# A change to a kernel

A Trainium2 kernel in Tile. Each change is traced through the code before it is run; then its result is given, and at the end why.

## The inputs

From the reference program:

~~~python
kernel_name = 'mk_adaln_attn_ffn_d2_seqx_r4_6bc801'
~~~

The reference program's inputs, by name, type and shape:

~~~text
x: float32 [2, 1024, 256]
itok_B_0_6: int32 [2]
itok_B_0_7: int32 [2]
itok_Sx32_0_1023: int32 [1024, 32]
condB_uprev: float32 [2]
itok_B_0_8: int32 [2]
mask_SxS_bk0: bool [1024, 1024]
mask_Sx32_bk1: bool [1024, 32]
L0_cond_down_w: float32 [8, 256, 128]
L0_cond_down_b: float32 [8, 128]
L0_cond_up_w: float32 [8, 128, 256]
L0_cond_up_b: float32 [8, 256]
L0_cond_ln_g: float32 [8, 256]
L0_cond_ln_b: float32 [8, 256]
L0_attn_key: float32 [4, 256, 256]
L0_attn_value: float32 [4, 256, 256]
L0_attn_time_maa_x: float32 [256]
L0_attn_time_maa_w: float32 [256]
L0_attn_time_maa_k: float32 [256]
L0_attn_time_maa_v: float32 [256]
L0_attn_time_maa_r: float32 [256]
L0_attn_time_maa_w1: float32 [256, 128]
L0_attn_time_maa_w2: float32 [4, 32, 256]
L0_attn_time_decay: float32 [256]
L0_attn_time_decay_w1: float32 [256, 64]
L0_attn_time_decay_w2: float32 [64, 256]
L0_attn_time_faaaa: float32 [4, 64]
L0_attn_W_r: float32 [256, 256]
L0_attn_W_k: float32 [256, 256]
L0_attn_W_v: float32 [256, 256]
L0_attn_W_o: float32 [256, 256]
L0_attn_ln_w: float32 [256]
L0_attn_ln_b: float32 [256]
L0_cond2_W1: float32 [256, 1024]
L0_cond2_b1: float32 [1024]
L0_cond2_W2: float32 [1024, 192]
L0_cond2_b2: float32 [192]
L0_cond2_We: float32 [8, 1024, 64]
L0_cond2_be: float32 [8, 64]
L0_ffn_Wg: float32 [256, 8]
L0_ffn_W1: float32 [8, 256, 1024]
L0_ffn_b1: float32 [8, 1024]
L0_ffn_W2: float32 [8, 1024, 256]
L0_ffn_b2: float32 [8, 256]
L1_cond_Wq: float32 [256, 256]
L1_cond_bq: float32 [256]
L1_cond_Wk: float32 [256, 256]
L1_cond_bk: float32 [256]
L1_cond_Wv: float32 [256, 256]
L1_cond_bv: float32 [256]
L1_cond_Wo: float32 [256, 256]
L1_cond_bo: float32 [256]
L1_attn_Wq: float32 [256, 16, 64]
L1_attn_Wk: float32 [256, 16, 64]
L1_attn_Wv: float32 [256, 16, 64]
L1_attn_Wo: float32 [16, 64, 256]
L1_cond2_W1: float32 [10, 256, 64]
L1_cond2_b1: float32 [10, 64]
L1_cond2_W2: float32 [10, 64, 256]
L1_cond2_b2: float32 [10, 256]
L1_cond2_gamma: float32 [10, 256]
L1_cond2_beta: float32 [10, 256]
L1_ffn_W_r: float32 [256, 256]
L1_ffn_W_k: float32 [256, 256]
L1_ffn_W_v: float32 [256, 256]
L1_ffn_mu_r: float32 [256]
L1_ffn_mu_k: float32 [256]
~~~

## The kernel

This version passes the check below. Parts that the changes do not touch are left out, as marked.

~~~python
from contextlib import ExitStack
import concourse.bass as bass
import concourse.tile as tile
from concourse import mybir
from concourse.ap import dram_disjoint_views
from concourse.masks import make_identity
from concourse._compat import with_exitstack
F32 = mybir.dt.float32
I32 = mybir.dt.int32
U8 = mybir.dt.uint8
AF = mybir.ActivationFunctionType
ALU = mybir.AluOpType
AX = mybir.AxisListType
PSUM = bass.MemoryType.PSUM
DRAM = bass.MemoryType.DRAM
P = 128
B = 2
S = 1024
T = B * S
C = 256
CK = 512
NCK = T // CK
NBLK = T // P
E = 8
CAP = 512
NSLOT = E * CAP
NEAR = 256
BIG = 1.0e30
ROW = C + 16
VEC_W = dict(
# ... lines 31 to 33 left out
VEC_AT = {}
# ... lines 35 to 38 left out
NVEC = _at
def cols(widths):
    at, out = 0, {}
    for n, w in widths:
        out[n] = (at, at + w)
        at += w
    return out, at
WA, NWA = cols([("w1", 256), ("r", 512), ("k", 512), ("v", 512), ("o", 512), ("dw1", 256), ("w2", 256), ("dw2", 256)])
W1C, NW1C = cols([("q", 512), ("k", 512), ("v", 512), ("o", 512)])
W1A, NW1A = cols([("q", 2048), ("k", 2048), ("v", 2048), ("o", 2048)])
WF, NWF = cols([("r", 512), ("k", 512), ("v", 512), ("g", 16)])
D0, ND0 = cols([("wd", 256), ("wu", 256), ("bd", 1), ("bu", 2), ("g", 2), ("b", 2)])
D2, ND2 = cols([("w1", 256), ("w2", 256), ("b1", 1), ("b2", 2), ("g", 2), ("b", 2)])
def tiles(tc, **how):
    return tc.tile_pool(reuse_waits="tile", **how)
class Ctx:
    def vec(self, name, i=0, n=1):
        a, _ = VEC_AT[name]
        return self.vecs[:, a + i : a + i + n]
def staggered(items, *steps):
    for i in range(len(items) + len(steps) - 1):
        for j, step in enumerate(steps):
            if 0 <= i - j < len(items):
                step(items[i - j])
def part(t, table, name, c=None):
    a, b = table[name]
    v = t[:, a:b]
    return v if c is None else v.rearrange("p (c n) -> p c n", c=c)
def setup(k, ctx):
    nc, tc, ins = k.nc, k.tc, k.ins
    cp = ctx.enter_context(tiles(tc, name="const", bufs=1))
    k.vecs = cp.tile([P, NVEC], F32, name="vecs")
    nc.sync.dma_start(out=k.vecs, in_=ins["vecs"])
    k.ident = cp.tile([P, P], F32, name="ident")
    make_identity(nc, k.ident)
    k.avg = cp.tile([P, P], F32, name="avg")
    nc.vector.memset(k.avg, 1.0 / C)
    k.sel64 = cp.tile([P, 2], F32, name="sel64")
# ... lines 77 to 79 left out
    k.ones = cp.tile([P, P], F32, name="ones")
    nc.vector.memset(k.ones, 1.0)
    k.eps = {}
    for n, e in (("ln", 1e-5), ("gn", 0.00064)):
        k.eps[n] = cp.tile([P, 1], F32, name=f"eps_{n}")
        nc.vector.memset(k.eps[n], e)
def load_adapter0(k, pool):
    nc, ins = k.nc, k.ins
    k.d0 = []
    for b in range(B):
        i = nc.sync.value_load(ins["ids"][0:1, b : b + 1], min_val=0, max_val=7)
        t = pool.tile([P, ND0], F32, name=f"d0_{b}")
        nc.sync.dma_start(out=t, in_=ins["d0"][bass.ds(i, 1)].rearrange("o p f -> p (o f)"))
        k.d0.append(t)
def load_attn0(k, pool, raw):
    k.wa = pool.tile([P, NWA], F32, name="wa")
    k.nc.sync.dma_start(out=k.wa, in_=k.ins["wa"])
    lvl = raw.tile([P, 6, P // 4], U8, name="lvl")
    k.nc.sync.dma_start(out=lvl, in_=k.ins["lvl"])
    k.lvl = pool.tile([P, 6, 2 * S // P, P // 4], U8, name="lvls")
    k.nc.gpsimd.tensor_copy(k.lvl, lvl.unsqueeze(2).to_broadcast([P, 6, 2 * S // P, P // 4]))
def load_cond2_0(k, pool):
    nc, ins = k.nc, k.ins
    k.c2w1 = pool.tile([P, 2, 1024], F32, name="c2w1")
    nc.sync.dma_start(out=k.c2w1, in_=ins["c2w1"])
    k.c2w2, k.c2b2 = [], []
    for b in range(B):
        i = nc.sync.value_load(ins["ids"][0:1, 2 + b : 3 + b], min_val=0, max_val=7)
        w = pool.tile([P, 8, C], F32, name=f"c2w2_{b}")
        nc.sync.dma_start(out=w[:, :, 0:192], in_=ins["c2w2"])
        nc.sync.dma_start(out=w[:, :, 192:256], in_=ins["c2we"][bass.ds(i, 1)].rearrange("o p k f -> p (o k) f"))
        v = pool.tile([P, 2], F32, name=f"c2b2_{b}")
# ... lines 112 to 116 left out
def load_late(k, pool):
    nc, ins = k.nc, k.ins
    k.wf = pool.tile([P, NWF], F32, name="wf")
    nc.sync.dma_start(out=k.wf, in_=ins["wf"])
    k.d2 = []
    for b in range(B):
        i = nc.sync.value_load(ins["ids"][0:1, 4 + b : 5 + b], min_val=0, max_val=9)
        t = pool.tile([P, ND2], F32, name=f"d2_{b}")
        nc.sync.dma_start(out=t, in_=ins["d2"][bass.ds(i, 1)].rearrange("o p f -> p (o f)"))
        k.d2.append(t)
def centre_weights(k, sp, pp, packed, table, n_wu, n_bu):
    nc = k.nc
    for t in packed:
        wu, bu = (part(t, table, n) for n in (n_wu, n_bu))
        m = sp.tile([P, 2], F32, name="cwm")
        nc.vector.reduce_sum(m[:, 0:1], wu, axis=AX.X)
        nc.vector.tensor_scalar_mul(m[:, 0:1], m[:, 0:1], 1.0 / C)
        nc.vector.tensor_scalar(wu, wu, m[:, 0:1], None, ALU.subtract)
        pb = pp.tile([P, CK], F32, name="nv")
        for c in range(2):
            nc.tensor.matmul(pb[:, 0:1], lhsT=k.avg, rhs=bu[:, c : c + 1], start=c == 0, stop=c == 1)
        nc.vector.tensor_copy(m[:, 1:2], pb[:, 0:1])
        nc.vector.tensor_scalar(bu, bu, m[:, 1:2], None, ALU.subtract)
def inverse_root(k, sp, var, eps):
    std = sp.tile(list(var.shape), F32, name="nstd")
    k.nc.scalar.activation(std, var, AF.Sqrt, bias=k.eps[eps])
    rs = sp.tile(list(var.shape), F32, name="nrs")
    k.nc.vector.reciprocal(rs, std)
    return rs
def adapter_steps(k, sp, pp, x, ch, dst, tables, names, hid):
    nc = k.nc
    packed, table = tables
    n_wd, n_wu, n_bd, n_bu = names
    b, t0 = ch // 2, ch * CK
    ts = slice(t0, t0 + CK)
    nb = CK // P
    wd = part(packed[b], table, n_wd, 2)
    wu, bd, bu, g, bb = (part(packed[b], table, n) for n in (n_wu, n_bd, n_bu, "g", "b"))
    both = sp.tile([P, CK], F32, name="both")
    nc.gpsimd.tensor_add(both, x[:, 0, ts], x[:, 1, ts])
    pz = pp.tile([P, CK], F32, name="ad", bufs=2)
    for c in range(2):
        nc.tensor.matmul(pz, lhsT=wd[:, c, :], rhs=x[:, c, ts], start=c == 0, stop=c == 1)
    z = sp.tile([P, CK], F32, name="z")
    nc.scalar.activation(z, pz, AF.Relu, bias=bd)
    pm = pp.tile([P, CK], F32, name="ad", bufs=2)
    nc.tensor.matmul(pm, lhsT=k.avg, rhs=both, start=True, stop=True)
    y = sp.tile([P, 2, CK], F32, name="y")
    for c in range(2):
        nc.vector.tensor_sub(y[:, c, :], x[:, c, ts], pm)
    yield
    py = [pp.tile([P, CK], F32, name="ad", bufs=2) for c in range(2)]
    for c in range(2):
        hs = slice(0, hid) if hid == P else slice(c * hid, (c + 1) * hid)
        nc.tensor.matmul(py[c], lhsT=wu[hs, c * P : (c + 1) * P], rhs=z[hs], start=True, stop=True)
    for c in range(2):
        nc.vector.scalar_tensor_tensor(y[:, c, :], py[c], bu[:, c : c + 1], y[:, c, :], ALU.add, ALU.add)
    sq = sp.tile([P, 2, CK], F32, name="nsq")
    nc.scalar.activation(sq, y, AF.Square)
    both = sp.tile([P, CK], F32, name="both")
    nc.gpsimd.tensor_add(both, sq[:, 0, :], sq[:, 1, :])
    yield
    pv = pp.tile([P, nb], F32, name="nv")
    for j in range(nb):
        nc.tensor.matmul(
            pv[:, j : j + 1], lhsT=both[:, j * P : (j + 1) * P], rhs=k.avg[:, 0:1], start=True, stop=True
        )
    rs = inverse_root(k, sp, pv, "ln")
    yield
    pb = pp.tile([P, CK], F32, name="ad", bufs=2)
    for j in range(nb):
        nc.tensor.matmul(
            pb[:, j * P : (j + 1) * P], lhsT=rs[:, j : j + 1].to_broadcast([P, P]), rhs=k.ident, start=True, stop=True
        )
    for c in range(2):
        t = sp.tile([P, CK], F32, name="t")
        nc.vector.scalar_tensor_tensor(t, y[:, c, :], g[:, c : c + 1], pb, ALU.mult, ALU.mult)
        nc.scalar.activation(dst[:, c, :], t, AF.Identity, bias=bb[:, c : c + 1])
    yield
def adapted(k, sp, pp, x, it, tables, names, hid):
    q = it["q"] = sp.tile([P, 2, CK + 1], F32, name="q", bufs=2)
    if it["ch"] % 2:
        k.nc.vector.tensor_copy(q[:, :, 0:1], it["prev"]["q"][:, :, CK : CK + 1])
    else:
        k.nc.vector.memset(q[:, :, 0:1], 0.0)
    yield from adapter_steps(k, sp, pp, x, it["ch"], q[:, :, 1:], tables, names, hid)
def together(order, **steps):
    for i in order:
        if i in steps:
            next(steps[i])
def tmix_in(k, x, r, kk, w, v):
    nc, tc = k.nc, k.tc
    wa = k.wa
    w1 = part(wa, WA, "w1", 2)
    W = {n: part(wa, WA, n, 2) for n in "rkv"}
    dw1 = part(wa, WA, "dw1", 2)
    w2 = part(wa, WA, "w2")
    dw2 = part(wa, WA, "dw2")
    with (
        tiles(tc, name="mxs", bufs=1) as sp,
        tiles(tc, name="adp", bufs=1, space=PSUM) as ap,
        tiles(tc, name="mxp", bufs=1, space=PSUM) as pp,
    ):
        centre_weights(k, sp, ap, k.d0, D0, "wu", "bu")
        def bank(i, shape=(P, CK)):
            return pp.tile(list(shape), F32, name=f"f{i}")
        def adapt(it):
            return adapted(k, sp, ap, x, it, (k.d0, D0), ("wd", "wu", "bd", "bu"), P)
        def mix(it):
            cur = it["q"][:, :, 1:]
            xx = sp.tile([P, 2, CK], F32, name="xx", bufs=2)
            nc.vector.tensor_sub(xx, it["q"][:, :, 0:CK], cur)
            xm = sp.tile([P, 2, CK], F32, name="xm")
            for c in range(2):
                nc.vector.scalar_tensor_tensor(
                    xm[:, c, :], xx[:, c, :], k.vec("maa_x", c), cur[:, c, :], ALU.mult, ALU.add
                )
            pm = ap.tile([P, CK], F32, name="pa")
            for c in range(2):
                nc.tensor.matmul(pm, lhsT=w1[:, c, :], rhs=xm[:, c, :], start=c == 0, stop=c == 1)
            m = sp.tile([P, CK], F32, name="m")
            nc.scalar.activation(m, pm, AF.Tanh)
            mixed = it["mixed"] = {n: sp.tile([P, 2, CK], F32, name=f"x{n}", bufs=2) for n in "wkvr"}
            yield
            for c in range(2):
                pf = [bank(f) for f in range(4)]
                for f in range(4):
                    fs = slice(f * 32, f * 32 + 32)
                    nc.tensor.matmul(pf[f], lhsT=w2[fs, c * P : (c + 1) * P], rhs=m[fs, :], start=True, stop=True)
                for f, n in enumerate("wkvr"):
                    t = mixed[n][:, c, :]
                    nc.vector.scalar_tensor_tensor(t, pf[f], k.vec(f"maa_{n}", c), xx[:, c, :], ALU.add, ALU.mult)
                    nc.gpsimd.tensor_add(t, t, cur[:, c, :])
                yield
        def project(it):
            b, l0 = it["ch"] // 2, (it["ch"] % 2) * CK
            mixed = it["mixed"]
            pd = bank(0)
            for c in range(2):
                nc.tensor.matmul(pd, lhsT=dw1[:, c, :], rhs=mixed["w"][:, c, :], start=c == 0, stop=c == 1)
            dd = sp.tile([P, CK], F32, name="dd")
            nc.scalar.activation(dd, pd, AF.Tanh)
            yield
# ... lines 260 to 265 left out
                        )
                    copy(dst[b][:, c, l0 : l0 + CK], pr)
                    yield
            pw = [bank(c) for c in range(2)]
            for c in range(2):
                hs = slice(64 * c, 64 * c + 64)
                nc.tensor.matmul(pw[c], lhsT=dw2[hs, c * P : (c + 1) * P], rhs=dd[hs], start=True, stop=True)
            for c in range(2):
                e = sp.tile([P, CK], F32, name="ew", bufs=2)
                nc.scalar.activation(e, pw[c], AF.Exp, bias=k.vec("td", c))
                nc.scalar.activation(w[b][:, c, l0 : l0 + CK], e, AF.Exp, scale=-1.0)
            yield
            for j in range(0, CK // P, 2):
                pv = bank(2 + j // 2, (P, 2, C))
                for jj in range(2):
                    for i in range(2):
                        nc.tensor.matmul(
                            pv[:, jj, :],
                            lhsT=mixed["v"][:, i, (j + jj) * P : (j + jj + 1) * P],
                            rhs=W["v"][:, i, :],
                            start=i == 0,
                            stop=i == 1,
                        )
                blk = (b * S + l0) // P + j
                nc.scalar.copy(v[:, blk : blk + 2, :], pv)
                yield
        def centre_values():
            wv = part(wa, WA, "v").rearrange("p (g d) -> p g d", d=64)
            mean = sp.tile([P, 8], F32, name="wvm")
            nc.vector.reduce_sum(mean, wv, axis=AX.X)
            nc.vector.tensor_scalar_mul(mean, mean, 1.0 / 64)
            nc.vector.tensor_sub(wv, wv, mean.unsqueeze(2).to_broadcast([P, 8, 64]))
        its = [dict(ch=ch) for ch in range(NCK)]
        for i in range(NCK + 2):
            steps = {}
            if i == 1:
                centre_values()
            for n, at, step in (("a", i, adapt), ("m", i - 1, mix), ("p", i - 2, project)):
                if 0 <= at < NCK:
                    its[at]["prev"] = its[at - 1]
                    steps[n] = step(its[at])
            together("apmpapmppaamppp", **steps)
def wkv(k, r, kk, w, v, y, x):
    nc, tc = k.nc, k.tc
    NC = S // P
    M = NC - 1
    H = P // 2
    halves = [slice(i * H, i * H + H) for i in range(2)]
    with (
        tiles(tc, name="wka", bufs=1) as ap,
        tiles(tc, name="wkq", bufs=1, space=PSUM) as qp,
    ):
        eye = ap.tile([P, H], F32, name="eye")
        nc.vector.tensor_add(eye, k.ident[:, 0:H], k.ident[:, H:P])
        A = [ap.tile([P, 2, 2, NC, P], F32, name=f"A{b}") for b in range(B)]
        tot = [w[b].rearrange("p c t -> p (c t)") for b in range(B)]
        for b in range(B):
            nc.gpsimd.memset(A[b][halves[1], :, :, :, H:P].rearrange("p a c n t -> p (a c n) t"), 0.0)
        def bank(pp, shape):
            return pp.tile(shape, F32, name="sc", bufs=4)
        def diagonal(pp, b, ru):
            for c in range(2):
                ps = [bank(pp, [P, NC, H]) for par in range(2)]
                for ck in range(NC):
                    for half in range(2):
                        ts = slice(ck * P + half * H, ck * P + (half + 1) * H)
                        for par in range(2):
                            nc.tensor.matmul(
                                ps[par][halves[half], ck, :],
                                lhsT=kk[b][halves[par], c, ts],
                                rhs=ru[halves[par], c, ts],
                                start=True,
                                stop=True,
                            )
                for par in range(2):
# ... lines 341 to 370 left out
        def decay(sp, b, l):
            h = 1 << l
            n = 2 * S // (2 * h)
            t2 = tot[b].rearrange("p (n two) -> p n two", two=2)
            kv = kk[b].rearrange("p c (n two h) -> p (c n) two h", two=2, h=h)
            rv = r[b].rearrange("p c (n two h) -> p (c n) two h", two=2, h=h)
            nc.gpsimd.tensor_mul(kv[:, :, 0, :], kv[:, :, 0, :], t2[:, :, 1].unsqueeze(2).to_broadcast([P, n, h]))
            nc.vector.tensor_mul(rv[:, :, 1, :], rv[:, :, 1, :], t2[:, :, 0].unsqueeze(2).to_broadcast([P, n, h]))
            nt = sp.tile([P, n], F32, name=f"tot{l}", bufs=2)
            nc.vector.tensor_mul(nt, t2[:, :, 0], t2[:, :, 1])
            tot[b] = nt
# ... lines 382 to 396 left out
        def states(sp, b):
            kt = sp.tile([P, NC, C], F32, name="kt", bufs=1)
            for n in range(0, M, 2):
                e = min(n + 2, M)
                pk = qp.tile([P, 2, C], F32, name="pk")
# ... lines 402 to 407 left out
            td = sp.tile([P, 2, H, M], F32, name="td")
# ... lines 409 to 413 left out
            pd = sp.tile([P, 2, H, M], F32, name="pd", bufs=1)
            for c in range(2):
                pu = qp.tile([P, NC, H], F32, name="pu")
# ... lines 417 to 427 left out
            st = sp.tile([P, 2, H, M], F32, name="st")
# ... lines 429 to 431 left out
        def output(sp, b, st, n):
            py = [qp.tile([P, 2, 2, 2, H], F32, name=f"py{half}") for half in range(2)]
            for c in range(2):
                for i in range(2):
                    ck = n + i
                    for par in range(2):
                        o = c * P + par * H
                        for half, hs in enumerate(halves):
# ... lines 440 to 446 left out
                            )
                    for own in range(2 if ck else 0):
                        for half, hs in enumerate(halves):
                            at = half if own == 0 else 1 - half
                            nc.tensor.matmul(
                                py[half][hs, c, i, own],
# ... lines 453 to 459 left out
            for a in range(2):
                t = sp.tile([P, 2, 2, H], F32, name="half")
                nc.scalar.copy(t, py[0][:, :, :, a])
                nc.vector.tensor_add(yv[:, :, :, a], t, py[1][:, :, :, 1 - a])
        with tiles(tc, name="wks", bufs=2) as sp, tiles(tc, name="wkp", bufs=1, space=PSUM) as pp:
            for b in range(B):
                ru = sp.tile([P, 2, S], F32, name="ru")
# ... lines 467 to 479 left out
        ):
            outs = [tmix_out(k, gs, gp, y, x, ch) for ch in range(NCK)]
            before = [states(sp, b) for b in range(B)]
            left = []
            for b in range(B):
                for n in range(0, NC, 2):
# ... lines 486 to 489 left out
                    if n % 4 == 2:
                        left.append(outs[(b * S + n * P) // CK])
            for steps in left:
                for _ in steps:
                    pass
def tmix_out(k, sp, pp, y, x, ch):
# ... lines 496 to 499 left out
    sq = sp.tile([P, 2, CK], F32, name="nsq")
    nc.scalar.activation(sq, y[:, :, ts], AF.Square)
    pv = pp.tile([P, nb * 4], F32, name="nv")
    for j in range(nb):
        for c in range(2):
            at = (j * 2 + c) * 2
            nc.tensor.matmul(pv[:, at : at + 2], lhsT=sq[:, c, j * P : (j + 1) * P], rhs=k.sel64, start=True, stop=True)
    rs = inverse_root(k, sp, pv, "gn")
    yield
    l = sp.tile([P, nb * 4, 64], F32, name="nl")
    nc.vector.tensor_copy(l, rs.unsqueeze(2).to_broadcast([P, nb * 4, 64]))
    yn = sp.tile([P, 2, CK], F32, name="yn", bufs=2)
    for c in range(2):
        pb = pp.tile([P, CK], F32, name="nb")
# ... lines 514 to 525 left out
    for c in range(2):
        po = pp.tile([P, CK], F32, name="pw", bufs=2)
# ... lines 528 to 532 left out
def cond2_0(k, x, o, choose, place):
# ... lines 534 to 538 left out
    ):
        end = len(C2CK) - 1
        for ch, (b0, nb) in enumerate(C2CK):
# ... lines 542 to 544 left out
            h = sp.tile([P, 8, CK], F32, name="h")
            for m in range(8):
                ph = pp.tile([P, CK], F32, name="ph")
# ... lines 548 to 554 left out
            for c in range(2):
                po = qp.tile([P, CK], F32, name="po")
# ... lines 557 to 569 left out
def to_tokens(k, pp, src, blk, name):
    nc = k.nc
    pt = pp.tile([P, C], F32, name=name)
    for c in range(2):
        nc.tensor.transpose(pt[:, c * P : (c + 1) * P], src[:, c, blk * P : (blk + 1) * P], k.ident)
    return pt
class Route:
    def __init__(self, k, c2, xs, rp, rt, pp, qp):
# ... lines 578 to 581 left out
        self.ct = rt.tile([P, NBLK, ROW], F32, name="ct")
        self.L = rt.tile([P, NBLK, E], F32, name="L")
        self.top = rt.tile([P, NBLK], F32, name="top")
        self.oh = [rt.tile([P, n, 2, E], F32, name=f"oh{ch}") for ch, (_, n) in enumerate(C2CK)]
        self.cum = rt.tile([P, NBLK, E], F32, name="cum")
        self.at = rt.tile([P, NBLK, 2], F32, name="at")
        self.kept = rt.tile([P, NBLK, 2], F32, name="kept")
        self.si = rt.tile([P, NBLK, 2], I32, name="si")
        self.run = rt.tile([P, 1, 2, E], F32, name="run", bufs=2)
        nc.vector.memset(self.run, 0.0)
        self.tri = tri = rt.tile([P, P], F32, name="tri")
# ... lines 593 to 596 left out
        def iota(name, shape, pattern, base, channel):
            t = rt.tile(shape, F32, name=name)
            nc.gpsimd.iota(
                t, pattern=pattern, base=base, channel_multiplier=channel, allow_small_or_imprecise_dtypes=True
            )
            return t
# ... lines 603 to 611 left out
    def choose(self, ch):
# ... lines 613 to 618 left out
        pl = self.pp.tile([P, CK // P, E], F32, name="pl")[:, 0:nb]
# ... lines 620 to 625 left out
        L = left = self.L[:, bs]
# ... lines 627 to 629 left out
        for kk in range(2):
            if kk == 0:
                mx = self.top[:, bs]
            else:
                mx = self.rt.tile([P, CK // P], F32, name="mx", bufs=2)[:, 0:nb]
            nc.vector.reduce_max(mx, left, axis=AX.X)
            cand = self.rt.tile([P, CK // P, E], F32, name="cand", bufs=2)[:, 0:nb]
            nc.vector.tensor_tensor(cand, left, mx.unsqueeze(2).to_broadcast(N3), ALU.is_equal)
            nc.vector.scalar_tensor_tensor(cand, cand, -16.0, self.ie[:, 0:nb], ALU.mult, ALU.add)
            first = self.rt.tile([P, CK // P], F32, name="first", bufs=2)[:, 0:nb]
# ... lines 640 to 642 left out
            if kk == 0:
                left = self.rt.tile([P, CK // P, E], F32, name="left", bufs=2)[:, 0:nb]
                nc.vector.scalar_tensor_tensor(left, o, -BIG, L, ALU.mult, ALU.add)
    def place(self, ch):
# ... lines 647 to 652 left out
        cum = self.pp.tile(N4, F32, name="pc")[:, 0:nb]
# ... lines 654 to 661 left out
        keep = self.rt.tile(N4, F32, name="keep", bufs=2)[:, 0:nb]
        nc.vector.scalar_tensor_tensor(keep, cum, float(CAP), oh, ALU.is_le, ALU.mult)
        slot = self.rt.tile(N4, F32, name="slots", bufs=2)[:, 0:nb]
# ... lines 665 to 667 left out
        at, kept = self.at[:, bs], self.kept[:, bs]
        nc.vector.reduce_sum(kept, keep, axis=AX.X)
        nc.vector.reduce_sum(at, slot, axis=AX.X)
        q = self.rt.tile([P, CK // P, 2], F32, name="q", bufs=2)[:, 0:nb]
# ... lines 672 to 682 left out
        run = self.rt.tile([P, 1, 2, E], F32, name="run", bufs=2)
# ... lines 684 to 686 left out
    def finish(self):
# ... lines 688 to 690 left out
        pc = self.pp.tile([P, CK // P, 2, E], F32, name="pc")
        nc.tensor.matmul(pc[:, 0, 0], lhsT=k.ones, rhs=self.run[:, 0, 0], start=True, stop=True)
        c1 = rt.tile([P, E], F32, name="c1")
        nc.vector.tensor_copy(c1, pc[:, 0, 0])
        k.more = rp.tile([P, E, CAP // P], F32, name="more")
# ... lines 696 to 701 left out
        k.cw = rp.tile([P, 2, NBLK], F32, name="cw")
        def bc(t):
            return t.unsqueeze(2).to_broadcast(N3)
        def tile3(name):
            return rt.tile(N3, F32, name=name)
        def tile2(name):
            return rt.tile([P, NBLK], F32, name=name)
# ... lines 709 to 730 left out
        for ch, (b0, nb) in enumerate(C2CK):
# ... lines 732 to 739 left out
def load_counts(k, pool):
    nc, ins = k.nc, k.ins
    k.idx = pool.tile([P, 8, 32], F32, name="idx")
    with tiles(k.tc, name="ldc", bufs=1) as lp:
        ii = lp.tile([P, 8, 32], I32, name="ii")
        nc.sync.dma_start(out=ii, in_=ins["idx"].rearrange("(q p) j -> p q j", p=P))
        mm = lp.tile([P, 8, 32], U8, name="mm")
        nc.sync.dma_start(out=mm, in_=ins["idxm"].rearrange("(q p) j -> p q j", p=P))
        mf = lp.tile([P, 8, 32], F32, name="mf")
# ... lines 749 to 752 left out
    k.lc = pool.tile([P, 8, NEAR], F32, name="lc")
    k.iok = pool.tile([P, S], F32, name="iok")
    nc.gpsimd.iota(k.iok, pattern=[[1, S]], base=0, channel_multiplier=0, allow_small_or_imprecise_dtypes=True)
def count_keys(k, sp, n, qb):
    nc = k.nc
    key = k.iok[:, 0 : n.shape[-1]]
    nc.vector.tensor_scalar(n, key, k.idx[:, qb, 0:1], None, ALU.is_equal)
    for j in range(1, 32):
        nc.vector.scalar_tensor_tensor(n, key, k.idx[:, qb, j : j + 1], n, ALU.is_equal, ALU.add)
    none = sp.tile([P, n.shape[-1]], F32, name="none")
    nc.vector.tensor_scalar(none, n, 0.0, -BIG, ALU.is_equal, ALU.mult)
    nc.vector.tensor_scalar_max(n, n, 1.0)
    nc.scalar.activation(n, n, AF.Ln)
    nc.vector.tensor_add(n, n, none)
def load_expert(k, wp, e):
    nc, ins = k.nc, k.ins
    w1 = wp.tile([P, 2, 1024], F32, name="w1")
    nc.sync.dma_start(out=w1, in_=ins["mw1"][e])
    w2 = wp.tile([P, 8, C], F32, name="w2")
    nc.sync.dma_start(out=w2, in_=ins["mw2"][e])
    return w1, w2
def moe(k, xs, ys, wp, loaded):
# ... lines 775 to 779 left out
    ):
        b2 = cp.tile([P, E * C], F32, name="b2")
        nc.sync.dma_start(out=b2, in_=ins["mb2"].to_broadcast([P, E * C]))
        rows = dram_disjoint_views(ys[:], E * 4)
        own = cp.tile([P, E, 4], F32, name="own")
# ... lines 785 to 787 left out
        for e in range(E):
            w1, w2 = loaded[e]
            xe, more = (sp.tile([P, 4, ROW], F32, name=n) for n in ("xe", "more"))
# ... lines 791 to 797 left out
            empty = sp.tile([P, 4], F32, name="empty")
            nc.vector.scalar_tensor_tensor(empty, no, 0.0, own[:, e], ALU.is_equal, ALU.mult)
            to = sp.tile([P, 4], F32, name="to")
            nc.vector.scalar_tensor_tensor(to, k.more[:, e], float(T), no, ALU.mult, ALU.add)
            row = sp.tile([P, 4], I32, name="row")
            nc.vector.scalar_tensor_tensor(row, to, -1.0, empty, ALU.add, ALU.add)
            xt = sp.tile([P, 2, CAP], F32, name="xt")
            for c in range(2):
                pt = pp.tile([P, CAP], F32, name="pt")
# ... lines 807 to 809 left out
            h = sp.tile([P, 8, CAP], F32, name="h")
            for m in range(8):
                ph = pp.tile([P, CAP], F32, name="ph")
# ... lines 813 to 817 left out
            ye = sp.tile([P, 4, C], F32, name="ye")
            for j in range(4):
                po = pp.tile([P, C], F32, name="po")
# ... lines 821 to 834 left out
def combine(k, x, ys):
    nc, tc = k.nc, k.tc
    with tiles(tc, name="mog", bufs=2) as gp, tiles(tc, name="moq", bufs=2, space=PSUM) as pp:
        for b4 in range(NCK):
            po = [pp.tile([P, CK], F32, name=f"po{c}") for c in range(2)]
            g = [gp.tile([P, 4, C], F32, name=f"g{kk}", bufs=4) for kk in range(2)]
# ... lines 841 to 843 left out
            for j in range(4):
                blk = b4 * 4 + j
                o = gp.tile([P, C], F32, name="o", bufs=4)
# ... lines 847 to 853 left out
def load_cond1(k, pool):
    nc, ins = k.nc, k.ins
    k.w1c = pool.tile([P, NW1C], F32, name="w1c")
    k.bk = pool.tile([P, 4], F32, name="bk")
# ... lines 858 to 863 left out
    u = pool.tile([P, B], F32, name="up")
    nc.sync.dma_start(out=u, in_=ins["up"].to_broadcast([P, B]))
    lam = pool.tile([P, B], F32, name="lam")
    nc.scalar.activation(lam, u, AF.Exp, scale=-5.0)
    nc.vector.tensor_scalar_mul(lam, lam, 10.0)
    k.sel = pool.tile([P, B], F32, name="sel")
    nc.vector.tensor_scalar(k.sel, lam, 1.0, None, ALU.is_ge)
    k.coef = pool.tile([P, B], F32, name="coef")
# ... lines 872 to 874 left out
    k.far = pool.tile([1, B + 1], I32, name="isfar")
def find_far(k, sp, pp):
    nc = k.nc
    far = sp.tile([P, B + 1], F32, name="far")
    nc.vector.reduce_max(far[:, 2:3], k.idx.rearrange("p q j -> p (q j)"), axis=AX.X)
    nc.vector.tensor_scalar(far[:, 2:3], far[:, 2:3], float(NEAR), None, ALU.is_ge)
    nc.vector.tensor_scalar(far[:, 0:2], k.sel, 1.0, None, ALU.is_lt)
    nc.vector.tensor_scalar_add(far[:, 0:2], far[:, 0:2], far[:, 2:3])
    nc.vector.tensor_add(far[:, 2:3], far[:, 0:1], far[:, 1:2])
    pf = pp.tile([1, B + 1], F32, name="pv")
    nc.tensor.matmul(pf, lhsT=k.ones[:, 0:1], rhs=far, start=True, stop=True)
    nc.vector.tensor_copy(k.far, pf)
def cond1_project(k, x, b, pp, qT, kT, v, keys):
# ... lines 888 to 891 left out
    for t0 in range(0, S, CK):
        for m in range(2):
            for dst, w, end in ((qT, wq, S), (kT, wk, keys)):
# ... lines 895 to 897 left out
                pq = pp.tile([P, CK], F32, name="pq")
# ... lines 899 to 907 left out
                if dst is qT:
                    nc.vector.tensor_scalar(dst[:, m, ls], pq[:, 0:n], k.vec("bq", m), 0.25, ALU.add, ALU.mult)
                else:
                    for par in range(2):
                        g = 2 * m + par
# ... lines 913 to 915 left out
    for j in range(0, keys // P, 2):
        pv = pp.tile([P, 2, C], F32, name="pv")
# ... lines 918 to 927 left out
def cond1_divide(k, sp, bank, aU, aT, qs):
    nc = k.nc
    a = sp.tile([P, 16, 16], F32, name="a")
    def divide():
        pa = bank([P, 4, P])
        for g in range(4):
            nc.tensor.transpose(pa[:, g, :], aU[g], k.ident)
        p4 = pa.rearrange("p g (r d) -> p (g r) d", d=32)
        rd = sp.tile([P, 16], F32, name="rd")
        nc.vector.reciprocal(rd, p4[:, :, 16])
        nc.vector.tensor_mul(a, p4[:, :, 0:16], rd.unsqueeze(2).to_broadcast([P, 16, 16]))
    def back():
        pb = bank([P, 4, P])
        a2 = a.rearrange("p h d -> p (h d)")
        for c in range(2):
            nc.tensor.transpose(pb[:, c, :], a2[:, c * P : (c + 1) * P], k.ident)
        for c in range(2):
            nc.vector.tensor_scalar_add(aT[:, c, qs], pb[:, c, :], k.vec("bv", c))
    return [divide, back]
def cond1_output(k, b, o, aT, bank, halves=(0, 1)):
    nc = k.nc
    wo = part(k.w1c, W1C, "o", 2)
    def step(half, c):
        ts = slice(b * S + half * CK, b * S + (half + 1) * CK)
        ls = slice(half * CK, (half + 1) * CK)
        po = bank([P, CK])
        for i in range(2):
            nc.tensor.matmul(po, lhsT=wo[:, i, c * P : (c + 1) * P], rhs=aT[:, i, ls], start=i == 0, stop=i == 1)
        nc.scalar.activation(o[:, c, ts], po, AF.Identity, bias=k.vec("bo", c))
    return [lambda half=half, c=c: step(half, c) for half in halves for c in range(2)]
def cond1_near(k, x, o, ys):
    nc, tc = k.nc, k.tc
    nkb = NEAR // P
    with tiles(tc, name="l1r", bufs=2) as rp:
        its = []
        with tiles(tc, name="l1a", bufs=2, space=PSUM) as pp:
            combine(k, x, ys)
            find_far(k, rp, pp)
            for b in range(B):
                qT = rp.tile([P, 2, S], F32, name="qT")
                kT = rp.tile([P, 4, NEAR], F32, name="kT")
                v = rp.tile([P, nkb, 16, 32], F32, name="v")
                aT = rp.tile([P, 2, S], F32, name="aT")
                cond1_project(k, x, b, pp, qT, kT, v, NEAR)
                its += [dict(at=(b, q0, g), qT=qT, kT=kT, v=v, aT=aT) for q0 in range(0, 8, 2) for g in range(4)]
        with (
            tiles(tc, name="l1s", bufs=2) as sp,
            tiles(tc, name="l1p", bufs=1, space=PSUM) as pp,
        ):
            def scores(it):
                b, q0, g = it["at"]
                it["ps"] = [pp.tile([P, 2, NEAR], F32, name=f"ps{i}") for i in range(4)]
# ... lines 980 to 990 left out
            def weights(it, half):
                b, q0, g = it["at"]
                for i in (2 * half, 2 * half + 1):
                    pe = sp.tile([P, 2, NEAR], F32, name="pe", bufs=10)
                    for j in range(2):
                        nm = sp.tile([P, 1], F32, name="nm", bufs=4)
# ... lines 997 to 1008 left out
            def turn(it, half):
                ptps = []
                for i in (2 * half, 2 * half + 1):
                    ptp = pp.tile([P, nkb, 2, P], F32, name="ptp", bufs=2)
                    for j in range(2):
                        for kb in range(nkb):
                            nc.tensor.transpose(ptp[:, kb, j, :], it["pe"][i][:, j, kb * P : (kb + 1) * P], k.ident)
                    ptps.append(ptp)
                for copy, ptp in zip((nc.vector.tensor_copy, nc.scalar.copy), ptps):
                    pt = sp.tile([P, nkb, 2, P], F32, name="pt", bufs=8)
                    copy(pt, ptp)
                    it.setdefault("pt", []).append(pt)
# ... lines 1021 to 1023 left out
            def bank(shape):
                spare.append(spare.pop(0))
                return pp.tile(shape, F32, name=spare[-1])
            def values(it):
                b, q0, g = it["at"]
                for _ in range(2 if len(later) > 4 else 1):
                    if later:
                        later.pop(0)()
                if g == 0:
                    state["aU"] = sp.tile([P, 4, 2, P], F32, name="aU")
                aU = state["aU"]
                po = pp.tile([P, 2, P], F32, name="po")
# ... lines 1036 to 1050 left out
                if q0 % 4 == 2:
                    later.extend(cond1_output(k, b, o, it["aT"], bank, [q0 // 4]))
            for i in range(len(its) + 2):
                it, ahead = (its[j] if 0 <= j < len(its) else None for j in (i, i - 1))
                if it:
                    scores(it)
# ... lines 1057 to 1059 left out
                if i >= 2:
                    values(its[i - 2])
                if it:
                    weights(it, 1)
                    turn(it, 0)
            spare += [f"ps{i}" for i in range(4)]
            if len(later) > 4:
                later[-5], later[-4] = later[-4], later[-5]
            for step in later:
                step()
def cond1_any(k, x, o, b):
    tc = k.tc
    with tiles(tc, name="l1r", bufs=1) as rp:
        qT = rp.tile([P, 2, S], F32, name="qT")
        kT = rp.tile([P, 4, S], F32, name="kT")
        v = rp.tile([P, 8, 16, 32], F32, name="v")
        aT = rp.tile([P, 2, S], F32, name="aT")
# ... lines 1077 to 1084 left out
        with tiles(tc, name="l1o", bufs=4, space=PSUM) as pp:
            for step in cond1_output(k, b, o, aT, lambda shape: pp.tile(shape, F32, name="po")):
                step()
def cond1_heads(k, b, qT, kT, v, aT, sp, pp, tp):
    nc, ins = k.nc, k.ins
    state = {}
    def scores(it):
        qb, h0 = it["at"]
        if h0 == 0:
            mk8 = sp.tile([P, S], U8, name="mk8")
            nc.sync.dma_start(out=mk8, in_=ins["mask"][qb * P : (qb + 1) * P, :])
            mk = sp.tile([P, S], F32, name="mk", bufs=1)
            nc.vector.tensor_scalar_add(mk, mk8, -1.0)
            t = state["bias", qb] = sp.tile([P, S], F32, name="bias")
# ... lines 1099 to 1101 left out
        ps = [pp.tile([P, S], F32, name=f"ps{i}", bufs=1) for i in range(2)]
# ... lines 1103 to 1114 left out
        for i in range(2):
            pe = sp.tile([P, S], F32, name="pe", bufs=4)
            nm = sp.tile([P, 1], F32, name="nm")
# ... lines 1118 to 1129 left out
    def turn(it):
        it["pt"] = []
        for pe in it["pe"]:
            pt = sp.tile([P, 8, P], F32, name="pt", bufs=4)
            for half in range(2):
                ptp = pp.tile([P, 4, P], F32, name="ptp")
# ... lines 1136 to 1138 left out
                if half == 0:
                    nc.vector.tensor_copy(pt[:, 0:4], ptp)
                else:
                    nc.scalar.copy(pt[:, 4:8], ptp)
            it["pt"].append(pt)
    def values(it):
        qb, h0 = it["at"]
        if h0 == 0:
            state["aU"] = sp.tile([P, 4, P], F32, name="aU")
        if h0 % 4 == 0:
            state["po"] = tp.tile([P, P], F32, name="po")
# ... lines 1150 to 1162 left out
        if h0 == 14:
            bank = lambda shape: tp.tile(shape, F32, name="pa")
            for step in cond1_divide(k, sp, bank, [aU[:, g, :] for g in range(4)], aT, slice(qb * P, (qb + 1) * P)):
                step()
    staggered([dict(at=(qb, h)) for qb in range(8) for h in range(0, 16, 2)], scores, turn, values)
def load_attn1(k, pool, names):
    for n in names:
        k.w1a[n] = pool.tile([P, 2048], F32, name=f"w1a{n}")
        k.nc.sync.dma_start(out=k.w1a[n], in_=part(k.ins["w1a"], W1A, n))
def attn1(k, ci, x):
    nc, tc = k.nc, k.tc
    wk, wv = (k.w1a[n].rearrange("p (c n) -> p c n", c=2) for n in "kv")
    NB = S // P
    G = S // 16
    with tiles(tc, name="a1r", bufs=1) as rp, tiles(tc, name="a1s", bufs=2) as sp:
        tri = rp.tile([P, 2, P], F32, name="tri")
        nc.gpsimd.memset(tri, 1.0)
        wbs = rp.tile([P, 4, G + 2 * P + G], F32, name="wbs")
# ... lines 1181 to 1202 left out
        near = rp.tile([P, 2, P], U8, name="near")
        for i, t in enumerate((wbs[:, 3, left], wbs[:, 0, right])):
            nc.vector.tensor_scalar(near[:, i], t, 0.0, None, ALU.is_ge)
        for b in range(B):
            kT = rp.tile([P, 8, S], F32, name="kT")
            v = rp.tile([P, NB, 1024], F32, name="v")
            g = rp.tile([P, 2, 2, G], F32, name="g")
            sk = rp.tile([P, 8, G], F32, name="sk")
            sv = rp.tile([P, 8, 2, 64], F32, name="sv")
# ... lines 1212 to 1217 left out
            with tiles(tc, name="a1a", bufs=3, space=PSUM) as pp:
                for m in range(8):
                    ms = slice(m * P, (m + 1) * P)
                    for half in range(2):
                        ts = slice(b * S + half * CK, b * S + (half + 1) * CK)
                        ls = slice(half * CK, (half + 1) * CK)
                        pq = pp.tile([P, CK], F32, name="pq")
# ... lines 1225 to 1227 left out
                    pg = pp.tile([P, G], F32, name="pg", bufs=2)
# ... lines 1229 to 1231 left out
                for half in range(2):
                    hs = slice(half * CK, (half + 1) * CK)
                    for j in range(NB):
                        pv = pp.tile([P, CK], F32, name="pv")
# ... lines 1236 to 1240 left out
                        if j % 2:
                            nc.scalar.copy(v[:, j, hs], pv)
                        else:
                            nc.vector.tensor_copy(v[:, j, hs], pv)
                    pv = pp.tile([P, CK], F32, name="pv")
# ... lines 1246 to 1260 left out
def attn1_heads(k, b, x, ci, kT, v, sk, sv, masks, rp, sp, pp, yp):
# ... lines 1262 to 1265 left out
    NB = S // P
    G = S // 16
    rows = {}
    W = 2 * P + G
    def inner(n):
        return 0 < n < NB - 1
    def queries(n):
        qT = rp.tile([P, 8, 2 * P], F32, name="qT", bufs=2)
        for m in range(0, 8, 4):
            pq = pp.tile([P, 4, 2 * P], F32, name="ps")
# ... lines 1276 to 1286 left out
    def scores(it):
# ... lines 1288 to 1292 left out
        k0 = max(0, n - 1) * P
        nk = 3 * P if inner(n) else 2 * P
        hps = [slice(64 * i, 64 * i + 64) for i in range(2)]
        keys = (slice(3 * P - nk, 3 * P), slice(G, G + nk))
# ... lines 1297 to 1299 left out
        for pair in range(2):
            ps = pp.tile([P, 2, CK], F32, name="ps")
            pe = sp.tile([P, 2, W], F32, name="pe", bufs=4)
            den = sp.tile([P, 2], F32, name="den", bufs=4)
            nm = sp.tile([P, 2], F32, name="nm", bufs=4)
# ... lines 1305 to 1314 left out
            for i in range(2):
                nc.vector.tensor_tensor_reduce(
                    out=pe[:, i],
                    in0=ps[:, i, used[i]],
                    in1=wbs[:, 0 if n == 0 else 3 if n == NB - 1 else 1 + i, (1 - i) * G : (1 - i) * G + W],
                    scale=-1.0,
                    scalar=0.0,
# ... lines 1322 to 1328 left out
            extra = sp.tile([P, 2], F32, name="extra", bufs=3)
            nc.scalar.activation(extra, nm, AF.Exp)
            rd = sp.tile([P, 2], F32, name="rd", bufs=3)
# ... lines 1332 to 1336 left out
    def turn(it):
        n, m = it["at"]
        pt = [yp.tile([P, 4, P], F32, name=f"pt{j}") for j in range(2)]
        pts = yp.tile([P, 2, P], F32, name="pts")
        for pair in range(2):
            pe = it["pe"][pair].rearrange("p i w -> p (i w)")
            for i in range(2):
                for j in range(2):
                    at = i * 3 * P + j * P
                    nc.tensor.transpose(pt[1 - j if i and inner(n) else j][:, 2 * pair + i, :], pe[:, at : at + P], k.ident)
            nc.tensor.transpose(pts[:, pair, :], pe[:, 2 * P : 3 * P], k.ident)
        ptt = it["pt"] = sp.tile([P, 3, 4, P], F32, name="ptt")
        its = it["pts"] = sp.tile([P, 2, P], F32, name="ptts")
        nc.scalar.copy(ptt[:, 0], pt[0])
        if inner(n):
            for i in range(2):
                nc.vector.tensor_mul(ptt[:, 1 + i], pt[1], tri[:, i : i + 1, :].to_broadcast([P, 4, P]))
        else:
            nc.vector.tensor_copy(ptt[:, 1], pt[1])
        nc.scalar.copy(its, pts)
    def values(it):
        n, m = it["at"]
        k0 = max(0, n - 1)
        if inner(n):
            blocks = [(0, v[:, n]), (1, v[:, n - 1]), (2, v[:, n + 1])]
        else:
            blocks = [(0, v[:, k0]), (1, v[:, k0 + 1])]
        blocks.append((3, sv.rearrange("p m i d -> p (m i d)")))
        if m % 4 == 0:
            rows["py"] = yp.tile([P, 4, P], F32, name="py")
        py = rows["py"]
        for pair in range(2):
            for j, keys in blocks:
                for i in range(2):
                    hs = slice((2 * (m + pair) + i) * 64, (2 * (m + pair) + i) * 64 + 64)
                    nc.tensor.matmul(
                        py[64 * i : 64 * i + 64, (m + pair) % 4, :],
                        lhsT=keys[:, hs],
                        rhs=it["pts"][:, pair, :] if j == 3 else it["pt"][:, j, 2 * pair + i, :],
                        start=j == 0,
                        stop=j == 3,
                    )
        m += 1
        if m % 4 == 3:
            if n % 2 == 0 and m == 3:
                rows["yT"] = rp.tile([P, 8, 2 * P], F32, name="yT")
            ns = slice((n % 2) * P, (n % 2 + 1) * P)
            nc.scalar.copy(rows["yT"][:, m - 3 : m + 1, ns], py)
        if m == 7 and n % 2 == 1:
            output(n)
    def output(n):
        yT = rows["yT"]
        ts = slice(b * S + (n - 1) * P, b * S + (n + 1) * P)
        po = pp.tile([P, 2, CK], F32, name="ps")
        for c in range(2):
            for m in range(8):
                nc.tensor.matmul(
                    po[:, c, 0 : 2 * P], lhsT=wo[:, m, c * P : (c + 1) * P], rhs=yT[:, m, :], start=m == 0, stop=m == 7
                )
        nc.vector.tensor_add(x[:, :, ts], x[:, :, ts], po[:, :, 0 : 2 * P])
    items = [dict(at=(n, m)) for n in range(NB) for m in range(0, 8, 2)]
    for i, it in enumerate(items):
        it["no"] = i
    staggered(items, scores, turn, values)
def ffn1(k, x, out):
    nc, tc = k.nc, k.tc
    wr, wk, wv = (part(k.wf, WF, n, 2) for n in "rkv")
    with (
        tiles(tc, name="f1s", bufs=2) as sp,
        tiles(tc, name="adp", bufs=1, space=PSUM) as ap,
        tiles(tc, name="f1p", bufs=5, space=PSUM) as pp,
    ):
        centre_weights(k, sp, ap, k.d2, D2, "w2", "b2")
        def adapt(it):
            return adapted(k, sp, ap, x, it, (k.d2, D2), ("w1", "w2", "b1", "b2"), 64)
        def ffn(it):
            ch = it["ch"]
            cur, prev = it["q"][:, :, 1:], it["q"][:, :, 0:CK]
            df = sp.tile([P, 2, CK], F32, name="df")
            nc.vector.tensor_sub(df, cur, prev)
            mix = {n: sp.tile([P, 2, CK], F32, name=f"x{n}") for n in "rk"}
            def mixed(n):
                for c in range(2):
                    nc.vector.scalar_tensor_tensor(
                        mix[n][:, c, :], df[:, c, :], k.vec(f"mu{n}", c), prev[:, c, :], ALU.mult, ALU.add
                    )
            def tokens(l, w, j0):
                t = pp.tile([P, 2, C], F32, name="f")
                for j in range(2):
                    js = slice((j0 + j) * P, (j0 + j + 1) * P)
                    for i in range(2):
                        nc.tensor.matmul(t[:, j, :], lhsT=l[:, i, js], rhs=w[:, i, :], start=i == 0, stop=i == 1)
                return t
            mixed("k")
            ka = sp.tile([P, 2, CK], F32, name="ka")
            for c in range(2):
                pk = pp.tile([P, CK], F32, name="f")
                for i in range(2):
                    nc.tensor.matmul(
                        pk, lhsT=wk[:, i, c * P : (c + 1) * P], rhs=mix["k"][:, i, :], start=i == 0, stop=i == 1
                    )
                nc.scalar.activation(ka[:, c, :], pk, AF.Relu)
            nc.gpsimd.tensor_mul(ka, ka, ka)
            yield
            mixed("r")
            o = sp.tile([P, 4, C], F32, name="o")
            for j in range(0, 4, 2):
                nc.scalar.activation(o[:, j : j + 2, :], tokens(mix["r"], wr, j), AF.Sigmoid)
                yield
            for j in range(0, 4, 2):
                px = pp.tile([P, 2, C], F32, name="f")
                for jj in range(2):
                    t0 = (ch * 4 + j + jj) * P
                    for c in range(2):
                        nc.tensor.transpose(px[:, jj, c * P : (c + 1) * P], x[:, c, t0 : t0 + P], k.ident)
                yield
                oj = o[:, j : j + 2, :]
                nc.vector.tensor_mul(oj, oj, tokens(ka, wv, j))
                nc.vector.tensor_add(oj, oj, px)
                t0 = (ch * 4 + j) * P
                nc.sync.dma_start(out=out[t0 : t0 + 2 * P, :].rearrange("(j p) f -> p j f", p=P), in_=oj)
                yield
        its = [dict(ch=ch) for ch in range(NCK)]
        for i in range(NCK + 1):
            steps = {}
            for n, at, step in (("a", i, adapt), ("f", i - 1, ffn)):
                if 0 <= at < NCK:
                    its[at]["prev"] = its[at - 1]
                    steps[n] = step(its[at])
            together("afaffaffaff", **steps)
@with_exitstack
def program(ctx: ExitStack, tc: tile.TileContext, ins, out):
    k = Ctx()
    k.nc, k.tc, k.ins = tc.nc, tc, ins
    nc = tc.nc
    dp = ctx.enter_context(tc.tile_pool(name="dram", bufs=1, space=DRAM))
    xs = dp.tile([2 * NSLOT + 2 * T, ROW], F32, name="xs")
    ys = dp.tile([3 * T + NSLOT, C], F32, name="ys")
    xp = ctx.enter_context(tiles(tc, name="xres", bufs=1))
    x = xp.tile([P, 2, T], F32, name="x")
    xv = ins["xT"].rearrange("(c p) t -> p c t", p=P)
    setup(k, ctx)
    for ch in range(NCK):
        ts = slice(ch * CK, (ch + 1) * CK)
        nc.scalar.dma_start(out=x[:, :, ts], in_=xv[:, :, ts])
    lp = ctx.enter_context(tiles(tc, name="late", bufs=1))
    with tiles(tc, name="w0", bufs=1) as wp:
        load_adapter0(k, wp)
        with tiles(tc, name="rkwv", bufs=1) as ap:
            r, kk, w = ([ap.tile([P, 2, S], F32, name=f"{n}{b}") for b in range(B)] for n in "rkw")
            v = ap.tile([P, NBLK, C], F32, name="v")
            with tiles(tc, name="zero", bufs=1) as zp:
                load_attn0(k, wp, zp)
                load_late(k, lp)
                z = zp.tile([P, ROW], F32, name="z")
                nc.vector.memset(z, 0.0)
                for t, n in ((xs, 2 * NSLOT), (ys, 2 * T)):
                    f = t.shape[-1]
                    for i in range(n // 1024):
                        nc.sync.dma_start(
                            out=t[i * 1024 : (i + 1) * 1024, :].rearrange("(p j) f -> p j f", p=P),
# ... lines 1498 to 1500 left out
            with tiles(tc, name="y0", bufs=1) as yp:
                y = yp.tile([P, 2, T], F32, name="y")
                wkv(k, r, kk, w, v, y, x)
    k.w1a = {}
    with tiles(tc, name="c", bufs=1) as cp, tiles(tc, name="w3k", bufs=1, side="right") as kp:
        c2 = cp.tile([P, 2, T], F32, name="c2")
# ... lines 1507 to 1538 left out
    def pm(w):
        c = w.shape[0] // P
        return w.reshape(c, P, -1).transpose(1, 0, 2).reshape(P, -1)
    def pv(v):
        return v.reshape(-1, P).T
    def twice(w, axis):
        return np.concatenate([w, w], axis)
    def quads(w):
        w = w.reshape(2, 4, 2, 16, *w.shape[1:])
        return w.swapaxes(1, 2).reshape(256, *w.shape[4:])
# ... lines 1549 to 1584 left out
    def pack(parts, table):
        return np.concatenate([parts[n] for n in table], -1)
# ... lines 1587 to 1607 left out
def kernel(**inputs):
# ... lines 1609 to 1612 left out
    ins = {
        n[3:]: nc.dram_tensor(n, v.shape, mybir.dt.from_np(v.dtype), kind="ExternalInput").ap()
        for n, v in arrays.items()
    }
    out = nc.dram_tensor("out_x", (T, C), F32, kind="ExternalOutput").ap()
# ... lines 1618 to 1622 left out
~~~

## The check

Each version is built for the chip and then run in the instruction-level simulator with its race detector on. The run must end, and the outputs must be finite and agree with the reference within bounds. A version can fail by a data race, a semaphore race, a deadlock, NaN or inf, wrong values, a read of memory that it has not written, or a refusal by the build. The simulator fills memory that was never written with NaN and refuses most reads of bytes that still belong to an earlier tile. Tile gives a tile its slot at its first write; tiles of one tag take their slots in the order in which the code first writes them, while other ready work may be reordered; a deadlock over slots is found when the kernel is built.

## Change 1, to the kernel above

~~~diff
--- before.py
+++ after.py
@@ -161,7 +161,7 @@
     nc.scalar.activation(z, pz, AF.Relu, bias=bd)
     pm = pp.tile([P, CK], F32, name="ad", bufs=2)
     nc.tensor.matmul(pm, lhsT=k.avg, rhs=both, start=True, stop=True)
-    y = sp.tile([P, 2, CK], F32, name="y")
+    y = sp.tile([P, 2, CK], F32, name="y", bufs=2)
     for c in range(2):
         nc.vector.tensor_sub(y[:, c, :], x[:, c, ts], pm)
     yield
@@ -171,7 +171,7 @@
         nc.tensor.matmul(py[c], lhsT=wu[hs, c * P : (c + 1) * P], rhs=z[hs], start=True, stop=True)
     for c in range(2):
         nc.vector.scalar_tensor_tensor(y[:, c, :], py[c], bu[:, c : c + 1], y[:, c, :], ALU.add, ALU.add)
-    sq = sp.tile([P, 2, CK], F32, name="nsq")
+    sq = sp.tile([P, 2, CK], F32, name="nsq", bufs=2)
     nc.scalar.activation(sq, y, AF.Square)
     both = sp.tile([P, CK], F32, name="both")
     nc.gpsimd.tensor_add(both, sq[:, 0, :], sq[:, 1, :])
@@ -194,7 +194,7 @@
         nc.scalar.activation(dst[:, c, :], t, AF.Identity, bias=bb[:, c : c + 1])
     yield
 def adapted(k, sp, pp, x, it, tables, names, hid):
-    q = it["q"] = sp.tile([P, 2, CK + 1], F32, name="q", bufs=2)
+    q = it["q"] = sp.tile([P, 2, CK + 1], F32, name="q", bufs=3)
     if it["ch"] % 2:
         k.nc.vector.tensor_copy(q[:, :, 0:1], it["prev"]["q"][:, :, CK : CK + 1])
     else:
@@ -296,15 +296,17 @@
             nc.vector.tensor_scalar_mul(mean, mean, 1.0 / 64)
             nc.vector.tensor_sub(wv, wv, mean.unsqueeze(2).to_broadcast([P, 8, 64]))
         its = [dict(ch=ch) for ch in range(NCK)]
-        for i in range(NCK + 2):
+        for i in range(NCK):
+            its[i]["prev"] = its[i - 1]
+        together("aabababb", a=adapt(its[0]), b=adapt(its[1]))
+        for i in range(NCK + 1):
             steps = {}
-            if i == 1:
+            if i == 0:
                 centre_values()
-            for n, at, step in (("a", i, adapt), ("m", i - 1, mix), ("p", i - 2, project)):
+            for n, at, step in (("a", i + 2, adapt), ("m", i, mix), ("p", i - 1, project)):
                 if 0 <= at < NCK:
-                    its[at]["prev"] = its[at - 1]
                     steps[n] = step(its[at])
-            together("apmpapmppaamppp", **steps)
+            together("apmpapmpapamppp", **steps)
 def wkv(k, r, kk, w, v, y, x):
     nc, tc = k.nc, k.tc
     NC = S // P
~~~

### Trace

1. The diff, in order.
 - `y` in `adapter_steps`: tag `y` goes to two slots (in pool `mxs`; ffn1's pool `f1s` already has two).
 - `sq`: tag `nsq` goes to two slots, likewise.
 - `q` in `adapted`: tag `q` goes from two to three slots of 2 x 513 x 4 = 4104 bytes, in both users.
 - `tmix_in`: the `prev` links are set up front; a prologue `together("aabababb", a=adapt(its[0]), b=adapt(its[1]))` interleaves chunks 0 and 1; the loop runs five trips with adapt at i + 2, mix at i, project at i - 1; `centre_values` moves to i = 0; the order string becomes `apmpapmpapamppp`.

2. Space. Outside `mxs`: x 16384, late 6208 + 4152, w0 4152 + 12288 + 3072, rkwv 49152 + 16384, zero 192 + 1088, constants without `vecs` about 1600, near 114700 bytes. Inside `mxs` after the change: q 12312, both 2048, z 2048, y 8192, nsq 8192, t 2048, xx 8192, xm 4096, m 2048, the four mixed tags 32768, dd 2048, ew 4096, near 88100. The sum is about 202800. The Trainium skill's SBUF page gives about 208 KiB usable on trn2, 212992 bytes, so roughly 10 KB remain for `vecs` (width left out) and padding. PSUM is unchanged at `nv`, two `ad`, `pa`, `f0` to `f3`: 8 banks.

3. Step counts. `adapter_steps` yields four times. `aabababb` has a at positions 1, 2, 4, 6 and b at 3, 5, 7, 8: four each. `apmpapmpapamppp` has a four times, m three times, p eight times, the same counts as the old string. `mix` yields 1 + 2 = 3. No generator is asked beyond its yields by the printed part of the change.

4. Is a slot ring stuck in the prologue? Tag `both` has one slot. Chunk 0's second `both` is read by the `pv` matmuls at position 4, while chunk 1's first `both` is written at position 3. The write must wait for those later reads. The `pv` matmuls need only `both` and the `nv` bank, which `centre_weights` has finished with; they do not need anything of chunk 1. Ready work may be reordered, so they can go ahead of chunk 1's `pm`. No cycle follows from this.

5. Tags `z`, `y`, `nsq`, `ad`. `z` of chunk 0 is read at position 2, before chunk 1 writes `z` at 3. `y` of chunk 0 lives to position 6 while chunk 1's starts at 3: two slots carry two values. `nsq` is consumed by the add in its own step. Every `ad` bank is written and drained inside one step. These hold.

6. The carried column in the prologue. Position 1, chunk 0: `ch % 2` is 0, so `k.nc.vector.memset(q[:, :, 0:1], 0.0)` writes column 0 only of chunk 0's `q`. The other 512 columns come through `dst = q[:, :, 1:]`, in `nc.scalar.activation(dst[:, c, :], t, AF.Identity, bias=bb[:, c : c + 1])`, which stands in the fourth step, after the third yield.
 Position 2 is chunk 0's second step; it writes `y`, `sq`, `both` and nothing of `q`.
 Position 3 is chunk 1's first step. `ch % 2` is 1, so it issues `k.nc.vector.tensor_copy(q[:, :, 0:1], it["prev"]["q"][:, :, CK : CK + 1])`. `its[1]["prev"]` is `its[0]`, whose `q` exists as a name. The source is column 512.
 Who has written column 512 of that tile? It is column 511 of `dst`, whose writer is at position 6. At position 3 there is no writer in code order.

7. Could dependency tracking repair the order? Dependencies follow the order in which the code issues accesses. A read issued before the write makes the later activation wait for the copy, not the other way round. The copy therefore reads bytes that this tile has not written, on every schedule. The slot is the first use of tag `q`, so no earlier q value lies there either.

8. What the value reaches. Column 0 of chunk 1's `q` feeds `nc.vector.tensor_sub(xx, it["q"][:, :, 0:CK], cur)`, hence `xx[:, :, 0]`, the mixed inputs and the recurrence. Never-written bytes there would be NaN, and nothing rewrites column 0 afterwards. The unwritten read comes before any of that.

9. The main loop. i = 0 adapts chunk 2 (even, memset), mixes chunk 0. i = 1 adapts chunk 3, whose copy reads chunk 2's column 512, written in trip 0; its `q` reuses chunk 0's slot, last read by mix(0) in trip 0. i = 2 mixes chunk 2, projects chunk 1, no adapt. i = 4 projects chunk 3 only. Three `q` slots cover this schedule, and all four chunks are mixed and projected once.

10. `centre_values` at i = 0 precedes the first project at i = 1, so `W["v"]` is centred before its first use. Part of `project` is left out; its printed steps keep their order against m, with five p steps before the third m in both strings. This place is sound.

11. `ffn1` keeps its one-chain order `afaffaffaff`; chunk i - 1 finishes all four adapter steps before chunk i starts, so its carried column is written in time. The third `q` slot there only loosens a wait.

12. Weighing. Space, rings, counts and the loop close. The prologue's copy of chunk 0's last column, three positions ahead of its only writer, is certain on every schedule. The forecast is a failure by a read of memory never written; NaN downstream would be its consequence.

Verdict before the run: it reads memory that it has not written, or goes out of bounds (chance of passing: 3 in 100).

### Result

The version read memory that it had not written, or went out of bounds.

~~~text
RuntimeError: Attempt to read data for sbuf tensor q_201 (id: 32) accessed memory that's uninitialized
~~~

## Trying a fix

Steps 6 and 7 found this fault. The tensor `q_201` (id 32) is a tile of tag `q`, likely chunk 0's, read by chunk 1's carried-column copy. A repair must issue that copy after position 6; the fourth step of `adapted` does, and keeps the prologue interleaved.

~~~diff
--- before.py
+++ after.py
@@ -196,9 +196,13 @@
 def adapted(k, sp, pp, x, it, tables, names, hid):
     q = it["q"] = sp.tile([P, 2, CK + 1], F32, name="q", bufs=3)
+    steps = adapter_steps(k, sp, pp, x, it["ch"], q[:, :, 1:], tables, names, hid)
+    for _ in range(3):
+        next(steps)
+        yield
     if it["ch"] % 2:
         k.nc.vector.tensor_copy(q[:, :, 0:1], it["prev"]["q"][:, :, CK : CK + 1])
     else:
         k.nc.vector.memset(q[:, :, 0:1], 0.0)
-    yield from adapter_steps(k, sp, pp, x, it["ch"], q[:, :, 1:], tables, names, hid)
+    yield from steps
 def together(order, **steps):
     for i in order:
~~~

Chunk 1's copy now stands at position 8, after chunk 0's activations at position 6 write column 512. The generator still yields four times, three in the loop and one in `yield from steps`. No tile or slot is added, and `q` tiles are still first written in chunk order. The remaining risk is a fault that the early stop hid, such as a race around the one-slot tag `both`; the build had already accepted that ring. Chance of passing: 90 in 100.

The patched version passed the check.

The run confirms that the copy at position 8 reads written bytes and that the build accepts the slots; the patched version was not run on a chip. The patch cures the fault and keeps the interleaved prologue. It gives up issuing the copy, and the even chunks' memset, before the first three adapter steps; the memset need not have moved. The copy could also stand in b's third step, position 7.

## Why change 1 failed

The deciding rule comes from the language: dependencies follow the order in which the code issues accesses, so a write issued later waits for the read and cannot supply it. Before the change, chunk 0 ran all four adapter steps in trip 0 and chunk 1 began in trip 1.

On a chip the copy would presumably take whatever bytes lay there as chunk 1's previous token, and nothing rewrites that column before `tensor_sub` forms `xx`, so wrong values would be expected there (inferred, not run).

The trace in hindsight. Steps 6 and 7 decided it. The counts of step 3 hold on recount, and the tags listed in step 2 come to 88088 bytes. The patched version keeps the prologue and the slot counts, which settles the doubts of steps 4 and 5 about the rings and of step 2 about space. Step 2 rested on the left-out width of `vecs`, and step 10 partly on left-out lines of `project`.

To carry over. When two chunks that ran one after the other are interleaved by an order string, find each value carried from one to the other and compare the position of its read with the position of the step that writes it; the dependency tracking keeps the issued order and does not supply the missing one.
